# GRU plus mixture-of-experts kernel in raw Bass: gate-bias preparation and start-up loads reworked, per-piece weight semaphores, final output block stored in two halves

A Trainium2 kernel in raw Bass, reviewed for correctness before it was run.

## The reference

~~~python
import numpy as np
import jax
import jax.numpy as jnp
def _softmax(x, axis=-1):
    return jax.nn.softmax(x, axis=axis)
def _gelu(x):
    return jax.nn.gelu(x, approximate=True)
def _silu(x):
    return jax.nn.silu(x)
def _sigmoid(x):
    return jax.nn.sigmoid(x)
def _layernorm(x, axis=-1, eps=1e-05):
    m = jnp.mean(x, axis=axis, keepdims=True)
    v = jnp.var(x, axis=axis, keepdims=True)
    return (x - m) / jnp.sqrt(v + eps)
def _scatter_add(tgt, idx, src, axis=0):
    return tgt.at[idx].add(src)
def _segment_sum(src, seg, n):
    return jax.ops.segment_sum(src, seg, n)
kernel_name = 'mk_adaln_ffn_d1_seqx_r4_f74301'
def setup_inputs(seed: int=0):
    np.random.seed(seed)
    _w = jnp.asarray
    def _rec_inputs():
        import jax
        import jax.numpy as jnp
        _rk = jax.random.key(seed)
        x = -1.394e-06 + 0.9999 * jax.random.normal(jax.random.fold_in(_rk, 1), (16, 256, 512), jnp.float32)
        _lenS = 256 - jax.random.randint(jax.random.fold_in(_rk, 7), (16,), 0, max(1, 256 // 4) + 1, jnp.int32)
        _lenS2 = 256 - jax.random.randint(jax.random.fold_in(_rk, 8), (16,), 0, max(1, 256 // 4) + 1, jnp.int32)
        cond_2048 = -0.00499425 + 1.0058 * jax.random.normal(jax.random.fold_in(_rk, 11), (16, 512), jnp.float32)
        return (x, cond_2048)
    x, cond_2048 = _rec_inputs()
    def _L0_cond_setup():
        import jax, jax.numpy as jnp
        import numpy as np
        B, T, D = (16, 128, 512)
        key = jax.random.key(seed)
        k0, k1, k2, k3 = jax.random.split(key, 4)
        scale = 1.0 / np.sqrt(D)
        return {'initial_state': jax.random.normal(k0, (B, D), jnp.float32), 'inputs': jax.random.normal(k1, (B, T, D), jnp.float32), 'W_ih': jax.random.normal(k2, (D, 3 * D), jnp.float32) * scale, 'W_hh': jax.random.normal(k3, (D, 3 * D), jnp.float32) * scale, 'b_ih': jnp.zeros((3 * D,), jnp.float32), 'b_hh': jnp.zeros((3 * D,), jnp.float32)}
    _L0_cond_all = _L0_cond_setup()
    _L0_cond_in = {k: v for k, v in _L0_cond_all.items() if k in ('W_ih', 'W_hh', 'b_ih', 'b_hh')}
    del _L0_cond_all
    def _L0_ffn_setup():
        import jax, jax.numpy as jnp
        import numpy as np
        IN_F, OUT_F = (512, 512)
        N_EXPERTS, RANK, TOP_K = (8, 128, 2)
        key = jax.random.key(seed)
        k_x, k_r, k_a, k_b = jax.random.split(key, 4)
        hidden_states = jax.random.normal(k_x, (4, 1024, IN_F), dtype=jnp.float32)
        router_w = jax.random.normal(k_r, (IN_F, N_EXPERTS), dtype=jnp.float32) * IN_F ** (-0.5)
        Wa = jax.random.normal(k_a, (N_EXPERTS, IN_F, RANK), dtype=jnp.float32) * IN_F ** (-0.5)
        Wb = jax.random.normal(k_b, (N_EXPERTS, RANK, OUT_F), dtype=jnp.float32) * RANK ** (-0.5)
        return {'hidden_states': hidden_states, 'router_w': router_w, 'Wa': Wa, 'Wb': Wb}
    _L0_ffn_all = _L0_ffn_setup()
    _L0_ffn_in = {k: v for k, v in _L0_ffn_all.items() if k in ('router_w', 'Wa', 'Wb')}
    del _L0_ffn_all
    return {'x': x, 'cond_2048': cond_2048, 'L0_cond_W_ih': _L0_cond_in['W_ih'], 'L0_cond_W_hh': _L0_cond_in['W_hh'], 'L0_cond_b_ih': _L0_cond_in['b_ih'], 'L0_cond_b_hh': _L0_cond_in['b_hh'], 'L0_ffn_router_w': _L0_ffn_in['router_w'], 'L0_ffn_Wa': _L0_ffn_in['Wa'], 'L0_ffn_Wb': _L0_ffn_in['Wb']}
def reference(x, cond_2048, L0_cond_W_ih, L0_cond_W_hh, L0_cond_b_ih, L0_cond_b_hh, L0_ffn_router_w, L0_ffn_Wa, L0_ffn_Wb):
    import jax
    import jax.numpy as jnp
    def _L0_cond_ref(initial_state, inputs, W_ih, W_hh, b_ih, b_hh):
        import jax, jax.numpy as jnp
        import numpy as np
        B, T, D = (16, 128, 512)
        def cell(h, x):
            gi = x @ W_ih + b_ih
            gh = h @ W_hh + b_hh
            i_r, i_z, i_n = jnp.split(gi, 3, axis=-1)
            h_r, h_z, h_n = jnp.split(gh, 3, axis=-1)
            r = jax.nn.sigmoid(i_r + h_r)
            z = jax.nn.sigmoid(i_z + h_z)
            n = jnp.tanh(i_n + r * h_n)
            h_new = (1.0 - z) * n + z * h
            return (h_new, h_new)
        xs = jnp.swapaxes(inputs, 0, 1)
        _, hs = jax.lax.scan(cell, initial_state, xs)
        return jnp.swapaxes(hs, 0, 1)
    def _L0_ffn_ref(hidden_states, router_w, Wa, Wb):
        import jax, jax.numpy as jnp
        import numpy as np
        IN_F, OUT_F = (512, 512)
        N_EXPERTS, RANK, TOP_K = (8, 128, 2)
        B, S, D = hidden_states.shape
        x = hidden_states.reshape(-1, D)
        norm = jnp.maximum(jnp.linalg.norm(x, axis=-1, keepdims=True), 1e-12)
        router_logits = x / norm @ router_w
        routing_weights = jax.nn.softmax(router_logits.astype(jnp.float32), axis=-1)
        rw, selected_experts = jax.lax.top_k(routing_weights, TOP_K)
        rw = rw / jnp.sum(rw, axis=-1, keepdims=True)
        rw = rw.astype(hidden_states.dtype)
        combine = jnp.sum(jax.nn.one_hot(selected_experts, N_EXPERTS, dtype=rw.dtype) * rw[..., None], axis=1)
        out = jnp.zeros((x.shape[0], OUT_F), dtype=hidden_states.dtype)
        for e in range(N_EXPERTS):
            out = out + combine[:, e, None] * (x @ Wa[e] @ Wb[e])
        return out.reshape(B, S, OUT_F)
    x = x + _L0_ffn_ref(_L0_cond_ref(cond_2048, x, L0_cond_W_ih, L0_cond_W_hh, L0_cond_b_ih, L0_cond_b_hh), L0_ffn_router_w, L0_ffn_Wa, L0_ffn_Wb)
    return x
_drawn_inputs = setup_inputs
def setup_inputs(seed=0):
    import zlib
    import numpy as np
    out = dict(_drawn_inputs(seed))
    spreads = {'L0_cond_b_ih': (0.0, 0.1), 'L0_cond_b_hh': (0.0, 0.1)}
    factors = {}
    for name, (base, spread) in spreads.items():
        noise = np.random.default_rng([zlib.crc32(name.encode()), seed]).standard_normal(out[name].shape)
        drawn = base * np.exp(spread * noise) if base else spread * noise
        out[name] = jnp.asarray(drawn.astype(out[name].dtype))
    for name, factor in factors.items():
        out[name] = (out[name] * factor).astype(out[name].dtype)
    return out
~~~

## The kernel before

This version passed the check below.

Parts that the change does not touch are left out, as marked.

~~~python
from contextlib import ExitStack
import concourse.bass as bass
from concourse import mybir
F32 = mybir.dt.float32
F16 = mybir.dt.float16
U32 = mybir.dt.uint32
ALU = mybir.AluOpType
ACT = mybir.ActivationFunctionType
P = 128
PART_SCALE = 128.0
PROD_SCALE = PART_SCALE * PART_SCALE
TERMS = ((0, 0), (0, 1), (1, 0))
NORM_FLOOR = 1e-12
HN, RG, ZG = 0, 1, 2
def wait(eng, sem, value):
    if value > 0:
        eng.wait_ge(sem, value)
def gru_moe_kernel(nc, x, cond, W_ih, W_hh, b_ih, b_hh, router_w, Wa, Wb, out):
    B, T, D = x.shape
    NE, _, R = Wa.shape
    K = D // P
    S = P // B
    NB = T // S
    DOWN, UP, ADD = S + 4, S + 5, S + 5
    AHEAD = 3
    FIRST = 3
# ... lines 27 to 29 left out
    with ExitStack() as ctx:
        def sb(name, shape, dt=F32):
            return ctx.enter_context(nc.sbuf_tensor(name, shape, dt))
        def ps(name, shape):
            return ctx.enter_context(nc.psum_tensor(name, shape, F32))
        def sem(name):
            return ctx.enter_context(nc.semaphore(name))
# ... lines 37 to 44 left out
        whh = sb("whh", [P, 2, K, K, 3 * P], F16)
        wx = sb("wx", [P, 2, K, K, 2 * P], F16)
        win = sb("win", [P, 2, K, K, P], F16)
        wa = sb("wa", [P, 2, K, NE, R], F16)
        wb = sb("wb", [P, 2, NE, D], F16)
        rw = sb("rw", [P, 2, K, NE], F16)
        bias_h = sb("bias_h", [P, 3, P])
        bias_i = sb("bias_i", [P, 3, P])
        bias_s = sb("bias_s", [P, 3, P])
        bias_hi = sb("bias_hi", [P, 3, P], F16)
        bias_own = sb("bias_own", [P, 3, P], F16)
        bias_row = sb("bias_row", [P, 3, P], F16)
        bias_sums = sb("bias_sums", [P, 2 * P])
        scale_rows = sb("scale_rows", [P, K, 32], F16)
        low_row = sb("low_row", [P, 1])
        step_rows = sb("step_rows", [P, 2])
        bias_n = sb("bias_n", [P, 32])
        bias_n_turned = sb("bias_n_turned", [P, 32])
        bias_n_scaled = sb("bias_n_scaled", [P, K])
        ones = sb("ones", [P, 1])
        root_pow = sb("root_pow", [P, 1])
# ... lines 66 to 69 left out
        XIN, XS = 5, 3
# ... lines 71 to 77 left out
        HB = 3
# ... lines 79 to 116 left out
        LAST = T - DOWN
        last_y, last_o = [zbank, ybank], [obank] + pairs + gates
        first_banks = [obank, ybank, obank]
        def n_at(b, m):
            return (nbank, obank, zbank, nbank)[m] if b == 0 else nbank
        def y_at(m):
            return ybank if m < LAST else last_y[(m - LAST) % 2]
        def o_at(m):
            return obank if m < LAST else last_o[(m - LAST) % len(last_o)]
        consts_ready = sem("consts_ready")
        cond_loaded = sem("cond_loaded")
        bias_loaded = sem("bias_loaded")
        bias_step = sem("bias_step")
        bias_done = sem("bias_done")
        bias_kept = sem("bias_kept")
        bias_put = sem("bias_put")
        whh_loaded = [sem(f"whh{k}_loaded") for k in range(K)]
        wih_loaded = [sem(f"wih{k}_loaded") for k in range(K)]
        wa_loaded, wb_loaded, rw_loaded = sem("wa_loaded"), sem("wb_loaded"), sem("rw_loaded")
        hi_split = sem("hi_split")
        win_hi_split = sem("win_hi_split")
        win_scaled = sem("win_scaled")
        win_split = sem("win_split")
        weights_split = sem("weights_split")
        xin_loaded = [sem(f"xin{i}_loaded") for i in range(2)]
        first_loaded = [sem(f"first{b}_loaded") for b in range(FIRST)]
        first_turned = sem("first_turned")
        ident_step = sem("ident_step")
# ... lines 145 to 182 left out
        y32_ready = sem("y32_ready")
        ylo_ready = sem("ylo_ready")
        last_ylo_ready = sem("last_ylo_ready")
        o_done = sem("o_done")
        acc_done = sem("acc_done")
        out_sent = sem("out_sent")
        N_CONST = 22
        SQ_STEPS, TOP_STEPS, RN_STEPS, COMB_STEPS = 2, 2, 2, 4
        SPLITS = []
        def split_ih(k):
            for g in range(2):
                src = wih32[:, k, g, :].rearrange("p (j c) -> p j c", j=K)
                parts = [wx[:, p, k, :, g * P:(g + 1) * P] for p in range(2)]
                SPLITS.append((wih_loaded[k], 16, src, parts[0], [(src, parts[0], parts[1])]))
        def split_hh(k):
            for g, col in ((0, RG), (1, ZG), (2, HN)):
                src = whh32[:, k, g, :, :]
                parts = [whh[:, p, k, :, col * P:(col + 1) * P] for p in range(2)]
                SPLITS.append((whh_loaded[k], 16 * K, src, parts[0], [(src, parts[0], parts[1])]))
        def win_parts(k):
            rows = wih32[:, k, 2, :].rearrange("p (j m c) -> p j m c", m=K, c=32)
            return rows, [win[:, p, k, :, :].rearrange("p m (j c) -> p j m c", c=32) for p in range(2)]
        for k in range(K):
            split_ih(k)
        N_IH_SPLITS = len(SPLITS)
        for k in range(K):
            split_hh(k)
        N_GRU_SPLITS = len(SPLITS)
        def split_wb(e):
            src = wb32[:, e, :]
            SPLITS.append((wb_loaded, 16, src, wb[:, 0, e, :], [(src, wb[:, 0, e, :], wb[:, 1, e, :])]))
        def split_wa(half):
            of = slice(half * NE // 2, (half + 1) * NE // 2)
            for k in range(K):
                src = wa32[k][:, of, :]
                parts = [wa[:, p, k, of, :] for p in range(2)]
                SPLITS.append((wa_loaded, 16 * K * K, src, parts[0], [(src, parts[0], parts[1])]))
        LATE = 2
        SPLITS.append((rw_loaded, 16 * K, rw32[:, :, :], rw[:, 0, :, :],
                       [(rw32[:, :, :], rw[:, 0, :, :], rw[:, 1, :, :])]))
        N_RW_SPLITS = len(SPLITS)
        wb_split_at, wa_split_at = {}, {}
        for half in range(2):
            if half:
                split_wa(0)
                wa_split_at[0] = len(SPLITS)
# ... lines 229 to 235 left out
        X_AT = 5
# ... lines 237 to 240 left out
        def _(sp):
            def load_x(b):
                wait(sp, acc_done, (b - XIN) * NE + 1)
                loaded = first_loaded[b] if b < FIRST else xin_loaded[b % 2]
                sp.dma_start(xin[:, b % XIN, :], x_blocks[b]).then_inc(loaded, 16)
            def turn_x(b):
                sp.wait_ge(xlo_ready, b + 1)
                wait(sp, pair_done, S // 2 * (b - XS + 1))
                wait(sp, gi_done, K * (b - XS + 1))
                for part in range(2):
                    sp.dma_start_transpose(xs[:, b % XS, part, :, :], xh[:, b % 2, part, :]).then_inc(x_turned[b % 2], 16)
            def store(f):
                sp.wait_ge(acc_done, (f + 1) * NE)
                sp.dma_start(out_blocks[f], outb[:, :]).then_inc(out_sent, 16)
            def load_hh(k):
                for j in range(K):
                    d0 = j * P + k * 32
                    sp.dma_start(whh32[32 * j:32 * j + 32, k, :, :, :].rearrange("p g j c -> p (g j c)"),
                                 W_hh[d0:d0 + 32, :]).then_inc(whh_loaded[k], 16)
            def load_wa(k):
                for j in range(K):
                    d0 = j * P + k * 32
                    sp.dma_start(wa32[k][32 * j:32 * j + 32, :, :],
                                 Wa[:, d0:d0 + 32, :].rearrange("e p r -> p e r")).then_inc(wa_loaded, 16)
            load_x(0)
            sp.wait_ge(consts_ready, 2)
            for j in range(K):
                sp.dma_start(cond_sb[32 * j:32 * j + B, :], cond[:, j * P:(j + 1) * P]).then_inc(cond_loaded, 16)
                for tile, vector in ((bias_h, b_hh), (bias_i, b_ih)):
                    sp.dma_start(tile[32 * j:32 * j + 2, :, :],
                                 vector.rearrange("(o g j c) -> j o g c", o=1, g=3, j=K)[j].broadcast_to([2, 3, P])
                                 ).then_inc(bias_loaded, 16)
                n0 = 2 * D + j * P
                sp.dma_start(bias_n[32 * j:32 * j + K, :], b_ih[n0:n0 + P].rearrange("(m c) -> m c", c=32)
                             ).then_inc(bias_loaded, 16)
            load_x(1)
            for k in range(K):
                load_hh(k)
            load_x(2)
            for k in range(K):
                sp.dma_start(rw32[:, k, :], router_w.rearrange("(j k c) e -> k j c e", j=K, k=K)[k]
                             ).then_inc(rw_loaded, 16)
            sp.wait_ge(weights_split, splits_before(N_IH_SPLITS))
            sp.wait_ge(win_split, K)
            sp.dma_start(wb32, Wb.rearrange("e r n -> r e n")).then_inc(wb_loaded, 16)
            load_wa(0)
            load_wa(1)
            load_x(3)
            sp.wait_ge(weights_split, splits_before(N_GRU_SPLITS))
            load_wa(2)
            load_wa(3)
            for i in range(NB + 2):
                if i >= 2:
                    store(i - 2)
                if i + 4 < NB:
                    load_x(i + 4)
                if i + 3 < NB:
                    turn_x(i + 3)
            sp.wait_ge(out_sent, 16 * NB)
        @block.gpsimd
        def _(pool):
            nc.gpsimd.memset(cond_sb[:, :], 0.0).then_inc(consts_ready, 1)
            nc.gpsimd.memset(bias_h[:, :, :], 0.0)
            nc.gpsimd.memset(bias_i[:, :, :], 0.0)
            nc.gpsimd.memset(bias_n[:, :], 0.0).then_inc(consts_ready, 1)
            nc.gpsimd.memset(st[:, :, :], 0.0).then_inc(consts_ready, 1)
            nc.gpsimd.memset(ones[:, :], 1.0).then_inc(consts_ready, 1)
            nc.gpsimd.memset(scale_rows[:, :, :], 0.0).then_inc(consts_ready, 1)
            nc.gpsimd.memset(root_pow[:, :], -0.5).then_inc(consts_ready, 1)
            nc.gpsimd.iota(expert_no[:, :], pattern=[[1, NE]], base=0, channel_multiplier=0,
                           allow_small_or_imprecise_dtypes=True).then_inc(consts_ready, 1)
            nc.gpsimd.memset(low_row[:, :], 1.0).then_inc(consts_ready, 1)
            nc.gpsimd.memset(step_rows[:, 0:1], 0.0).then_inc(consts_ready, 1)
            nc.gpsimd.memset(step_rows[:, 1:2], 1.0).then_inc(consts_ready, 1)
            nc.gpsimd.iota(col_less_row[:, :], pattern=[[1, P]], base=0, channel_multiplier=-1,
                           allow_small_or_imprecise_dtypes=True).then_inc(ident_step, 1)
            pool.wait_ge(ident_step, 1)
            nc.gpsimd.tensor_scalar(ident[:, :], col_less_row[:, :], 0.0, None, ALU.is_equal).then_inc(ident_step, 1)
            pool.wait_ge(ident_step, 2)
            pool.wait_ge(consts_ready, 10)
            for j in range(K):
                own = slice(32 * j, 32 * j + B)
                nc.gpsimd.memset(low_row[32 * j:32 * j + 1, :], 0.0)
                nc.gpsimd.memset(scale_rows[32 * j:32 * j + 2, j, :], PART_SCALE).then_inc(consts_ready, 1)
                nc.gpsimd.memset(step_rows[own, 0:1], 1.0).then_inc(consts_ready, 1)
                nc.gpsimd.memset(step_rows[own, 1:2], 0.0).then_inc(consts_ready, 1)
            def split_win(k):
                pool.wait_ge(win_hi_split, k + 1)
                pool.wait_ge(win_scaled, k + 1)
                hi, lo = win_parts(k)[1]
                nc.gpsimd.tensor_tensor(lo, x128[:, :].rearrange("p (j m c) -> p j m c", m=K, c=32), hi, ALU.subtract
                                        ).then_inc(win_split, 1)
            def split_x(b, half, n):
                of = slice(half * D // 2, (half + 1) * D // 2)
                pool.wait_ge(xhi_ready, b + 1)
                pool.wait_ge(x_scaled, b - 2)
                pool.wait_ge(both_parts_ready, 2 * (n + 2))
                low = nc.gpsimd.tensor_tensor(xh[:, b % 2, 1, of], x128[:, of], xh[:, b % 2, 0, of], ALU.subtract)
                if half:
                    low.then_inc(xlo_ready, 1)
            def fold_squares(f, n):
                pool.wait_ge(sq_ready, f + 1)
                if n < T:
                    pool.wait_ge(both_parts_ready, 2 * (n + 2))
                nc.gpsimd.tensor_tensor(sq2[:, :], sq[:, 0:2 * P], sq[:, 2 * P:4 * P], ALU.add).then_inc(sq_step, 1)
            def add_squares(f, n):
                pool.wait_ge(sq_step, f * SQ_STEPS + 1)
                wait(pool, logits_done, f)
                if n < T:
                    pool.wait_ge(both_parts_ready, 2 * (n + 2))
                nc.gpsimd.tensor_tensor(sqs[:, :], sq2[:, 0:P], sq2[:, P:2 * P], ALU.add).then_inc(sq_step, 1)
            def low_y(m):
                pool.wait_ge(yhi_ready, m + 1)
                pool.wait_ge(y32_ready, m + 1)
                wait(pool, o_done, m - 1)
                nc.gpsimd.tensor_tensor(y[:, m % 2, 1, :], y32[:, :], y[:, m % 2, 0, :], ALU.subtract
                                        ).then_inc(ylo_ready, 1)
            def invert_norm(f):
                r0, most = f * RN_STEPS, NORM_FLOOR * PROD_SCALE
                pool.wait_ge(router_read, f + 1)
                nc.gpsimd.tensor_scalar(normf[:, :], router[:, NE:NE + 1], PROD_SCALE, most * most, ALU.mult, ALU.max
                                        ).then_inc(rnorm_step, 1)
                pool.wait_ge(rnorm_step, r0 + 1)
                wait(pool, wt_ready, f)
                nc.gpsimd.tensor_tensor(rnorm[:, :], normf[:, :], root_pow[:, :], ALU.pow).then_inc(rnorm_step, 1)
            def gaps(f):
                pool.wait_ge(top_step, f * TOP_STEPS + 1)
                wait(pool, wt_ready, f)
                nc.gpsimd.tensor_tensor(gap[:, 0:1], top[:, 0:1], top[:, 1:2], ALU.subtract).then_inc(gap_ready, 1)
                nc.gpsimd.tensor_tensor(gap[:, 1:2], top[:, 1:2], top[:, 0:1], ALU.subtract).then_inc(gap_ready, 1)
                pool.wait_ge(top_step, (f + 1) * TOP_STEPS)
                nc.gpsimd.tensor_copy(top_no[:, :], top_at[:, :]).then_inc(gap_ready, 1)
            def combine(f):
                c0 = f * COMB_STEPS
                pool.wait_ge(wt_ready, f + 1)
                nc.gpsimd.tensor_scalar(wts[:, :], wt[:, :], 1 / PROD_SCALE, None, ALU.mult).then_inc(comb_step, 1)
                pool.wait_ge(comb_step, c0 + 1)
                pool.wait_ge(gap_ready, 3 * (f + 1))
                for t in range(2):
                    nc.gpsimd.tensor_scalar(pick[:, t, :], expert_no[:, :], top_no[:, t:t + 1], wts[:, t:t + 1],
                                            ALU.is_equal, ALU.mult).then_inc(comb_step, 1)
                pool.wait_ge(comb_step, c0 + 3)
                wait(pool, acc_done, f * NE)
                nc.gpsimd.tensor_tensor(comb[:, :], pick[:, 0, :], pick[:, 1, :], ALU.add).then_inc(comb_step, 1)
            for k in range(K):
                split_win(k)
            def beside(n):
                i, s = n // S, n % S
                if s == 1 and 1 <= i:
                    fold_squares(i - 1, n)
                if s == 2 and 1 <= i:
                    add_squares(i - 1, n)
                if s in (0, 4) and 1 <= i and i + 2 < NB:
                    split_x(i + 2, s // 4, n)
                if 0 <= n - DOWN:
# ... lines 396 to 404 left out
            add_squares(NB - 1, T)
            invert_norm(NB - 1)
            gaps(NB - 1)
            combine(NB - 1)
        @block.scalar
        def _(act):
            for k in range(K):
                act.dma_start(wih32[:, k, :, :].rearrange("p g n -> p (g n)"), W_ih[k * P:(k + 1) * P, :]
                              ).then_inc(wih_loaded[k], 16)
            def split_win(k):
                rows, (hi, _) = win_parts(k)
                act.wait_ge(wih_loaded[k], 16)
                nc.scalar.activation(hi, rows, ACT.Copy, scale=PART_SCALE).then_inc(win_hi_split, 1)
                wait(act, win_split, k)
                nc.scalar.activation(x128[:, :], wih32[:, k, 2, :], ACT.Copy, scale=PART_SCALE).then_inc(win_scaled, 1)
            def split_weights(n):
                loaded, count, src, hi, _ = SPLITS[n]
                act.wait_ge(loaded, count)
                nc.scalar.activation(hi, src, ACT.Copy, scale=PART_SCALE).then_inc(hi_split, 1)
            def split_first(b):
                act.wait_ge(first_turned, b + 1)
                nc.scalar.activation(xs[:, b, 0, :, :].rearrange("p k t -> p (k t)"), first_banks[b][:, :], ACT.Copy,
                                     scale=PART_SCALE).then_inc(xhi_ready, 1)
            def split_x(b):
                act.wait_ge(xin_loaded[b % 2], 16 * ((b - FIRST) // 2 + 1))
# ... lines 430 to 432 left out
            def scale_x(b):
                wait(act, xlo_ready, b)
                act.wait_ge(win_split, K)
                nc.scalar.activation(x128[:, :], xin[:, b % XIN, :], ACT.Copy, scale=PART_SCALE).then_inc(x_scaled, 1)
            def seed(n):
                q = n % 2
# ... lines 439 to 464 left out
            def gru_step(n):
                act.wait_ge(rh_summed, n + 1)
                nc.scalar.activation(rr[:, :], pre[:, RG, :, :].rearrange("p k b -> p (k b)"), ACT.Sigmoid,
                                     scale=1 / PROD_SCALE).then_inc(r_ready, 1)
                act.wait_ge(z_summed, n + 1)
                zpre = pre[:, ZG, :, :].rearrange("p k b -> p (k b)")
                nc.scalar.activation(zz[:, :, :].rearrange("p k b -> p (k b)"), zpre, ACT.Sigmoid,
                                     scale=1 / PROD_SCALE).then_inc(z_ready, 1)
                nc.scalar.activation(omz[:, :], zpre, ACT.Sigmoid, scale=-1 / PROD_SCALE)
                act.wait_ge(npre_ready, n + 1)
                nc.scalar.activation(nn[:, :], npre[:, :, :].rearrange("p k b -> p (k b)"), ACT.Tanh,
                                     scale=1 / PROD_SCALE).then_inc(n_ready, 1)
                if n + 1 < T:
                    seed_z(n + 1)
# ... lines 479 to 534 left out
            def last_experts():
                square(NB - 1)
                for m in range(LAST, T):
                    split_y(m)
                    if m in (LAST, LAST + 1):
                        gather_states(NB - 1, m - LAST)
                    if m == LAST + 3:
                        read_router(NB - 1)
                    if m == LAST + 4:
                        weigh(NB - 1)
            act.wait_ge(consts_ready, 4)
            nc.scalar.activation(table_use[:, :], ones[:, :], ACT.Sigmoid)
            split_first(0)
            for k in range(K):
                split_weights(2 * k)
                split_weights(2 * k + 1)
                split_win(k)
            for n in range(N_IH_SPLITS, N_GRU_SPLITS):
                split_weights(n)
                if n == N_IH_SPLITS + 2:
                    split_first(1)
                if n == N_IH_SPLITS + 3:
                    act.wait_ge(bias_step, 2)
                    add_gi_bias(0, 0)
                    add_gi_bias(0, 1)
                    add_gi_bias(0, 2)
                    keep_biases()
            add_gi_bias(0, 3)
            copy_high(-1)
            act.wait_ge(consts_ready, N_CONST)
            act.wait_ge(primed, 2)
            seed(0)
# ... lines 567 to 575 left out
        def _(dve):
            def split_first(b):
                hi, lo = [xs[:, b, part, :, :].rearrange("p k t -> p (k t)") for part in range(2)]
                dve.wait_ge(xhi_ready, b + 1)
                nc.vector.scalar_tensor_tensor(out=lo, in0=first_banks[b][:, :], scalar=PART_SCALE, in1=hi,
                                               op0=ALU.mult, op1=ALU.subtract).then_inc(xlo_ready, 1)
            def split_weights(n):
                dve.wait_ge(hi_split, n + 1)
                for src, hi, lo in SPLITS[n][4]:
                    nc.vector.scalar_tensor_tensor(out=lo, in0=src, scalar=PART_SCALE, in1=hi, op0=ALU.mult,
                                                   op1=ALU.subtract).then_inc(weights_split, 1)
            def prepare_bias():
                dve.wait_ge(bias_loaded, 16 * 3 * K)
                nc.vector.transpose(bias_n_turned[:, :], bias_n[:, :]).then_inc(bias_step, 1)
                dve.wait_ge(bias_step, 1)
                nc.vector.tensor_scalar(bias_n_scaled[:, :], bias_n_turned[:, 0:K], PROD_SCALE, None, ALU.mult
                                        ).then_inc(bias_step, 1)
                nc.vector.tensor_tensor(bias_s[:, RG:ZG + 1, :], bias_h[:, 0:2, :], bias_i[:, 0:2, :], ALU.add
                                        ).then_inc(bias_step, 1)
                nc.vector.tensor_copy(bias_s[:, HN, :], bias_h[:, 2, :]).then_inc(bias_step, 1)
                dve.wait_ge(bias_step, 4)
                nc.vector.tensor_scalar(bias_hi[:, :, :], bias_s[:, :, :], PART_SCALE, None, ALU.mult
                                        ).then_inc(bias_step, 1)
                dve.wait_ge(bias_step, 5)
                dve.wait_ge(consts_ready, N_CONST)
                nc.vector.tensor_scalar(bias_own[:, :, :], bias_hi[:, :, :], low_row[:, :], None, ALU.mult
                                        ).then_inc(bias_step, 1)
                dve.wait_ge(bias_step, 6)
                nc.vector.scalar_tensor_tensor(out=bias_row[:, :, :].rearrange("p g c -> p (g c)"),
                                               in0=bias_s[:, :, :].rearrange("p g c -> p (g c)"), scalar=PART_SCALE,
                                               in1=bias_own[:, :, :].rearrange("p g c -> p (g c)"),
                                               op0=ALU.mult, op1=ALU.subtract).then_inc(bias_step, 1)
            def high_low(n):
                dve.wait_ge(h_ready, n + 2)
                nc.vector.tensor_tensor(hparts[:, past(n), :, n % S, B:2 * B], hist[:, past(n), :, n % S, :],
                                        st[:, :, 0:B], ALU.subtract).then_inc(both_parts_ready, 1)
            def prepare_state():
                dve.wait_ge(cond_loaded, 16 * K)
                nc.vector.transpose(cond_t[:, :, :].rearrange("p k c -> p (k c)"), cond_sb[:, :]).then_inc(cond_turned, 1)
                dve.wait_ge(cond_turned, 1)
                nc.vector.tensor_scalar(hist[:, past(-1), :, S - 1, :], cond_t[:, :, 0:B], PART_SCALE, None, ALU.mult
                                        ).then_inc(h_ready, 1)
                dve.wait_ge(h_ready, 1)
                dve.wait_ge(primed, 2)
                nc.vector.tensor_copy(st[:, :, 0:B], hist[:, past(-1), :, S - 1, :]).then_inc(hhi_ready, 1)
                dve.wait_ge(hhi_ready, 1)
                high_low(-1)
            def gru_step(n):
# ... lines 624 to 628 left out
                nc.vector.tensor_tensor(pre[:, 0:2, :, :].rearrange("p g k b -> p (g k) b"), tr[:, 0:2 * K, 0:B],
                                        tr[:, 0:2 * K, B:2 * B], ALU.add).then_inc(rh_summed, 1)
                dve.wait_ge(z_done, n + 1)
                nc.vector.transpose(tr[:, 2 * K:3 * K, :].rearrange("p k c -> p (k c)"), zbank[:, 0:P]
                                    ).then_inc(z_turned, 1)
                dve.wait_ge(z_turned, n + 1)
                nc.vector.tensor_tensor(pre[:, ZG, :, :], tr[:, 2 * K:3 * K, 0:B], tr[:, 2 * K:3 * K, B:2 * B],
                                        ALU.add).then_inc(z_summed, 1)
                dve.wait_ge(r_ready, n + 1)
                nc.vector.tensor_tensor(rhn[:, :, :].rearrange("p k b -> p (k b)"), rr[:, :],
                                        pre[:, HN, :, :].rearrange("p k b -> p (k b)"), ALU.mult).then_inc(rhn_ready, 1)
                if n % S == 0:
                    dve.wait_ge(gi_ready, K * (n // S + 1))
                dve.wait_ge(rhn_ready, n + 1)
                nc.vector.tensor_tensor(npre[:, :, :], rhn[:, :, :], gi_n[:, n // S % 2, :, n % S * B:(n % S + 1) * B],
                                        ALU.add).then_inc(npre_ready, 1)
                dve.wait_ge(z_ready, n + 1)
                nc.vector.tensor_tensor(v[:, :, :], zz[:, :, :], hist[:, past(n - 1), :, (n - 1) % S, :], ALU.mult)
                dve.wait_ge(n_ready, n + 1)
                nc.vector.scalar_tensor_tensor(out=u[:, :], in0=nn[:, :], scalar=PART_SCALE, in1=omz[:, :],
                                               op0=ALU.mult, op1=ALU.mult).then_inc(u_ready, 1)
                dve.wait_ge(u_ready, n + 1)
                uu = u[:, :].rearrange("p (k b) -> p k b", b=B)
                nc.vector.tensor_tensor(st[:, :, 0:B], uu, v[:, :, :], ALU.add).then_inc(hhi_ready, 1)
                nc.vector.tensor_tensor(hist[:, past(n), :, n % S, :], uu, v[:, :, :], ALU.add).then_inc(h_ready, 1)
                high_low(n)
            def rank_experts(f):
                dve.wait_ge(router_read, f + 1)
                wait(dve, gap_ready, 3 * f)
                nc.vector.max(top[:, :], router[:, 0:NE]).then_inc(top_step, 1)
                dve.wait_ge(top_step, f * TOP_STEPS + 1)
                nc.vector.max_index(top_at[:, :], top[:, :], router[:, 0:NE]).then_inc(top_step, 1)
            def split_y(m):
                dve.wait_ge(yhi_ready, m + 1)
# ... lines 663 to 665 left out
            def add_expert(m):
                f, e = m // NE, m % NE
                dve.wait_ge(o_done, m + 1)
                if e == 0:
                    dve.wait_ge(comb_step, (f + 1) * COMB_STEPS)
                if e == NE - 1:
                    wait(dve, out_sent, 16 * f)
                wait(dve, acc_done, m)
                nc.vector.scalar_tensor_tensor(out=(outb if e == NE - 1 else acc)[:, :], in0=o_at(m)[:, :],
                                               scalar=comb[:, e:e + 1],
                                               in1=(xin[:, f % XIN, :] if e == 0 else acc[:, :]),
                                               op0=ALU.mult, op1=ALU.add).then_inc(acc_done, 1)
            def beside(n):
                i, s = n // S, n % S
                if 0 <= n - ADD < T:
# ... lines 681 to 707 left out
        def _(pe):
            def turned(b, k, part):
                return xs[:, b % XS, part, k, :]
            def turn_first(b):
# ... lines 712 to 714 left out
                for k in range(K):
                    mm = nc.tensor.transpose(first_banks[b][:, k * P:(k + 1) * P], xin[:, b, k * P:(k + 1) * P],
                                             ident[:, :])
                mm.then_inc(first_turned, 1)
            def wait_turned(b):
                if b < FIRST:
                    pe.wait_ge(xlo_ready, b + 1)
                else:
                    pe.wait_ge(x_turned[b % 2], 32 * ((b - FIRST) // 2 + 1))
            def pair_part(p, half):
                bank, b, t0 = pairs[p % 2], 2 * p // S, 2 * p % S * B
                if half == 0:
# ... lines 727 to 730 left out
                for k in (2 * half, 2 * half + 1):
                    for ph, pw in TERMS:
                        for j in range(K):
                            mm = nc.tensor.matmul(bank[32 * j:32 * j + 32, P:3 * P], turned(b, k, ph)[:, t0:t0 + 2 * B],
                                                  wx[:, pw, k, j, :], start=False, stop=(k == K - 1),
                                                  skip_group_check=True)
                if half:
                    mm.then_inc(pair_done, 1)
            def put_first_biases():
                pe.wait_ge(bias_step, 7)
                for bank in pairs:
                    for j in range(K):
                        mm = nc.tensor.matmul(bank[32 * j:32 * j + 32, 0:3 * P], scale_rows[:, j, :],
                                              bias_row[:, :, :].rearrange("p g c -> p (g c)"), start=True, stop=True,
                                              skip_group_check=True)
                mm.then_inc(bias_done, 1)
            def n_part(b, m, half):
                for i in range(6 * half, 6 * half + 6):
                    k, (ph, pw) = i // len(TERMS), TERMS[i % len(TERMS)]
                    if i == 0:
                        wait_turned(b)
                        if b or m == K - 1:
                            pe.wait_ge(gi_ready, K * b + m if b else 1)
                    if b >= 2 and m == 2 and i == 0:
                        pe.wait_ge(router_read, b - 1)
                    mm = nc.tensor.matmul(n_at(b, m)[:, 0:P], win[:, pw, k, m, :], turned(b, k, ph),
                                          start=(i == 0), stop=(i == 11), skip_group_check=True)
                if half:
                    mm.then_inc(gi_done, 1)
            def state_part(n):
                g = gates[n % 2]
# ... lines 762 to 771 left out
                for k in range(K):
                    for j in range(K):
                        mm = nc.tensor.matmul(g[32 * j:32 * j + 32, 0:2 * P], prior[:, k, :], whh[:, 0, k, j, 0:2 * P],
                                              start=False, stop=(k == K - 1), skip_group_check=True)
                mm.then_inc(rh_done, 1)
                pe.wait_ge(z_seeded, n + 1)
                for k in range(K):
# ... lines 779 to 781 left out
                for k in range(K):
                    for j in range(K):
                        mm = nc.tensor.matmul(zbank[32 * j:32 * j + 32, 0:P], prior[:, k, :],
                                              whh[:, 0, k, j, 2 * P:3 * P], start=False, stop=(k == K - 1),
                                              skip_group_check=True)
                mm.then_inc(z_done, 1)
            def route(f):
                if f == 0:
                    pe.wait_ge(weights_split, splits_before(N_RW_SPLITS))
                if f == NB - 2:
                    pe.wait_ge(gi_ready, K * NB)
                wait(pe, router_read, f)
                pe.wait_ge(sq_step, (f + 1) * SQ_STEPS)
# ... lines 795 to 798 left out
                for k in range(K):
                    for ph, pw in TERMS:
                        mm = nc.tensor.matmul(nbank[:, P:P + NE], hf[:, ph, k, :], rw[:, pw, k, :], start=(n == 0),
                                              stop=(n == 3 * K - 1), skip_group_check=True)
                        n += 1
                mm.then_inc(logits_done, 1)
            def expert_down(m):
                f, e = m // NE, m % NE
# ... lines 807 to 818 left out
                for k in range(K):
                    for ph, pw in TERMS:
# ... lines 821 to 823 left out
                        n += 1
                mm.then_inc(y_done, 1)
            def expert_up(m):
                if m < LAST:
# ... lines 828 to 830 left out
                if m <= LAST:
                    wait(pe, acc_done, m)
                elif m < LAST + len(last_o):
                    pe.wait_ge(seeded, T)
                    pe.wait_ge(z_turned, T)
                    pe.wait_ge(rh_turned, T)
                else:
                    pe.wait_ge(acc_done, m - len(last_o) + 1)
                if m in wb_split_at:
                    pe.wait_ge(weights_split, splits_before(wb_split_at[m]))
                for n, (ph, pw) in enumerate(TERMS):
                    mm = nc.tensor.matmul(o_at(m)[:, :], y[:, m % 2, ph, :], wb[:, pw, m % NE, :],
                                          start=(n == 0), stop=(n == 2))
                mm.then_inc(o_done, 1)
            def beside(n):
                i, s = n // S, n % S
# ... lines 847 to 858 left out
            def last_experts():
                expert_down(LAST)
                expert_down(LAST + 1)
                for m in range(LAST - 1, T):
# ... lines 863 to 865 left out
                    if m == LAST + 1:
                        route(NB - 1)
            pe.wait_ge(consts_ready, N_CONST)
            zeros = st[:, :, :].rearrange("p k c -> p (k c)")
            for g in gates:
                for c in range(2):
                    mm = nc.tensor.matmul(g[:, c * P:(c + 1) * P], zeros, zeros, start=(c == 0), stop=(c == 1),
                                          skip_group_check=True)
                mm.then_inc(primed, 1)
            pe.wait_ge(ident_step, 2)
            turn_first(0)
# ... lines 877 to 891 left out
_INS = ['x', 'cond_2048', 'L0_cond_W_ih', 'L0_cond_W_hh', 'L0_cond_b_ih', 'L0_cond_b_hh', 'L0_ffn_router_w',
        'L0_ffn_Wa', 'L0_ffn_Wb']
def kernel(**inputs):
# ... lines 895 to 899 left out
    for name in _INS:
        a = np.ascontiguousarray(inputs[name])
        arrays[f"in_{name}"] = a
        args.append(nc.dram_tensor(f"in_{name}", a.shape, mybir.dt.from_np(a.dtype), kind="ExternalInput").ap())
    shape = inputs['x'].shape
    args.append(nc.dram_tensor("out_0", shape, F32, kind="ExternalOutput").ap())
# ... lines 906 to 908 left out
~~~

## The change

The change shortens the start and the tail of the kernel. Gate biases are summed on GpSimd and spread over the pair banks by one fp32 matmul per bank, which replaces the fp16 high/low rows built on VectorE. The recurrent-weight loads are shared between the SP and ACT queues, and the expert weights get a semaphore per piece so that splitting can begin before everything has arrived. The last expert's accumulation and store run in two column halves, so that the first store overlaps the second add.

~~~diff
--- before.py
+++ after.py
@@ -50,14 +50,10 @@
         rw = sb("rw", [P, 2, K, NE], F16)
         bias_h = sb("bias_h", [P, 3, P])
         bias_i = sb("bias_i", [P, 3, P])
         bias_s = sb("bias_s", [P, 3, P])
-        bias_hi = sb("bias_hi", [P, 3, P], F16)
-        bias_own = sb("bias_own", [P, 3, P], F16)
-        bias_row = sb("bias_row", [P, 3, P], F16)
         bias_sums = sb("bias_sums", [P, 2 * P])
-        scale_rows = sb("scale_rows", [P, K, 32], F16)
-        low_row = sb("low_row", [P, 1])
+        spread_rows = sb("spread_rows", [P, P])
         step_rows = sb("step_rows", [P, 2])
         bias_n = sb("bias_n", [P, 32])
         bias_n_turned = sb("bias_n_turned", [P, 32])
         bias_n_scaled = sb("bias_n_scaled", [P, K])
@@ -125,15 +121,19 @@
             return obank if m < LAST else last_o[(m - LAST) % len(last_o)]
         consts_ready = sem("consts_ready")
         cond_loaded = sem("cond_loaded")
         bias_loaded = sem("bias_loaded")
+        bias_n_loaded = sem("bias_n_loaded")
+        bias_n_step = sem("bias_n_step")
         bias_step = sem("bias_step")
         bias_done = sem("bias_done")
         bias_kept = sem("bias_kept")
         bias_put = sem("bias_put")
         whh_loaded = [sem(f"whh{k}_loaded") for k in range(K)]
         wih_loaded = [sem(f"wih{k}_loaded") for k in range(K)]
-        wa_loaded, wb_loaded, rw_loaded = sem("wa_loaded"), sem("wb_loaded"), sem("rw_loaded")
+        wa_loaded = [sem(f"wa{k}_loaded") for k in range(K)]
+        wb_loaded = [sem(f"wb{half}_loaded") for half in range(2)]
+        rw_loaded = sem("rw_loaded")
         hi_split = sem("hi_split")
         win_hi_split = sem("win_hi_split")
         win_scaled = sem("win_scaled")
         win_split = sem("win_split")
@@ -185,9 +185,11 @@
         last_ylo_ready = sem("last_ylo_ready")
         o_done = sem("o_done")
         acc_done = sem("acc_done")
         out_sent = sem("out_sent")
-        N_CONST = 22
+        last_half_done = sem("last_half_done")
+        last_half_sent = sem("last_half_sent")
+        N_CONST = 17
         SQ_STEPS, TOP_STEPS, RN_STEPS, COMB_STEPS = 2, 2, 2, 4
         SPLITS = []
         def split_ih(k):
             for g in range(2):
@@ -201,23 +203,26 @@
                 SPLITS.append((whh_loaded[k], 16 * K, src, parts[0], [(src, parts[0], parts[1])]))
         def win_parts(k):
             rows = wih32[:, k, 2, :].rearrange("p (j m c) -> p j m c", m=K, c=32)
             return rows, [win[:, p, k, :, :].rearrange("p m (j c) -> p j m c", c=32) for p in range(2)]
+        def hh_piece(k, j):
+            d0 = j * P + k * 32
+            return whh32[32 * j:32 * j + 32, k, :, :, :].rearrange("p g j c -> p (g j c)"), W_hh[d0:d0 + 32, :]
         for k in range(K):
             split_ih(k)
         N_IH_SPLITS = len(SPLITS)
         for k in range(K):
             split_hh(k)
         N_GRU_SPLITS = len(SPLITS)
         def split_wb(e):
             src = wb32[:, e, :]
-            SPLITS.append((wb_loaded, 16, src, wb[:, 0, e, :], [(src, wb[:, 0, e, :], wb[:, 1, e, :])]))
+            SPLITS.append((wb_loaded[e // (NE // 2)], 16, src, wb[:, 0, e, :], [(src, wb[:, 0, e, :], wb[:, 1, e, :])]))
         def split_wa(half):
             of = slice(half * NE // 2, (half + 1) * NE // 2)
             for k in range(K):
                 src = wa32[k][:, of, :]
                 parts = [wa[:, p, k, of, :] for p in range(2)]
-                SPLITS.append((wa_loaded, 16 * K * K, src, parts[0], [(src, parts[0], parts[1])]))
+                SPLITS.append((wa_loaded[k], 16 * K, src, parts[0], [(src, parts[0], parts[1])]))
         LATE = 2
         SPLITS.append((rw_loaded, 16 * K, rw32[:, :, :], rw[:, 0, :, :],
                        [(rw32[:, :, :], rw[:, 0, :, :], rw[:, 1, :, :])]))
         N_RW_SPLITS = len(SPLITS)
@@ -250,40 +255,44 @@
                 for part in range(2):
                     sp.dma_start_transpose(xs[:, b % XS, part, :, :], xh[:, b % 2, part, :]).then_inc(x_turned[b % 2], 16)
             def store(f):
                 sp.wait_ge(acc_done, (f + 1) * NE)
-                sp.dma_start(out_blocks[f], outb[:, :]).then_inc(out_sent, 16)
-            def load_hh(k):
-                for j in range(K):
-                    d0 = j * P + k * 32
-                    sp.dma_start(whh32[32 * j:32 * j + 32, k, :, :, :].rearrange("p g j c -> p (g j c)"),
-                                 W_hh[d0:d0 + 32, :]).then_inc(whh_loaded[k], 16)
+                if f < NB - 1:
+                    sp.dma_start(out_blocks[f], outb[:, :]).then_inc(out_sent, 16)
+                else:
+                    sp.dma_start(out_blocks[f, :, :, 0:D // 2], outb[:, 0:D // 2]).then_inc(out_sent, 16)
+            def load_hh(k, j):
+                to, rows = hh_piece(k, j)
+                sp.dma_start(to, rows).then_inc(whh_loaded[k], 16)
             def load_wa(k):
                 for j in range(K):
                     d0 = j * P + k * 32
                     sp.dma_start(wa32[k][32 * j:32 * j + 32, :, :],
-                                 Wa[:, d0:d0 + 32, :].rearrange("e p r -> p e r")).then_inc(wa_loaded, 16)
+                                 Wa[:, d0:d0 + 32, :].rearrange("e p r -> p e r")).then_inc(wa_loaded[k], 16)
             load_x(0)
             sp.wait_ge(consts_ready, 2)
             for j in range(K):
                 sp.dma_start(cond_sb[32 * j:32 * j + B, :], cond[:, j * P:(j + 1) * P]).then_inc(cond_loaded, 16)
                 for tile, vector in ((bias_h, b_hh), (bias_i, b_ih)):
-                    sp.dma_start(tile[32 * j:32 * j + 2, :, :],
-                                 vector.rearrange("(o g j c) -> j o g c", o=1, g=3, j=K)[j].broadcast_to([2, 3, P])
-                                 ).then_inc(bias_loaded, 16)
+                    sp.dma_start(tile[32 * j:32 * j + 1, :, :],
+                                 vector.rearrange("(o g j c) -> j o g c", o=1, g=3, j=K)[j]).then_inc(bias_loaded, 16)
                 n0 = 2 * D + j * P
                 sp.dma_start(bias_n[32 * j:32 * j + K, :], b_ih[n0:n0 + P].rearrange("(m c) -> m c", c=32)
-                             ).then_inc(bias_loaded, 16)
+                             ).then_inc(bias_n_loaded, 16)
             load_x(1)
             for k in range(K):
-                load_hh(k)
-            load_x(2)
+                load_hh(k, 0)
+                load_hh(k, 1)
             for k in range(K):
                 sp.dma_start(rw32[:, k, :], router_w.rearrange("(j k c) e -> k j c e", j=K, k=K)[k]
                              ).then_inc(rw_loaded, 16)
+            load_x(2)
             sp.wait_ge(weights_split, splits_before(N_IH_SPLITS))
             sp.wait_ge(win_split, K)
-            sp.dma_start(wb32, Wb.rearrange("e r n -> r e n")).then_inc(wb_loaded, 16)
+            sp.wait_ge(whh_loaded[K - 1], 16 * K)
+            for half in range(2):
+                of = slice(half * NE // 2, (half + 1) * NE // 2)
+                sp.dma_start(wb32[:, of, :], Wb[of, :, :].rearrange("e r n -> r e n")).then_inc(wb_loaded[half], 16)
             load_wa(0)
             load_wa(1)
             load_x(3)
             sp.wait_ge(weights_split, splits_before(N_GRU_SPLITS))
@@ -296,33 +305,32 @@
                     load_x(i + 4)
                 if i + 3 < NB:
                     turn_x(i + 3)
             sp.wait_ge(out_sent, 16 * NB)
+            sp.wait_ge(last_half_sent, 16)
         @block.gpsimd
         def _(pool):
             nc.gpsimd.memset(cond_sb[:, :], 0.0).then_inc(consts_ready, 1)
             nc.gpsimd.memset(bias_h[:, :, :], 0.0)
             nc.gpsimd.memset(bias_i[:, :, :], 0.0)
             nc.gpsimd.memset(bias_n[:, :], 0.0).then_inc(consts_ready, 1)
             nc.gpsimd.memset(st[:, :, :], 0.0).then_inc(consts_ready, 1)
             nc.gpsimd.memset(ones[:, :], 1.0).then_inc(consts_ready, 1)
-            nc.gpsimd.memset(scale_rows[:, :, :], 0.0).then_inc(consts_ready, 1)
+            nc.gpsimd.memset(spread_rows[:, :], 0.0).then_inc(consts_ready, 1)
             nc.gpsimd.memset(root_pow[:, :], -0.5).then_inc(consts_ready, 1)
             nc.gpsimd.iota(expert_no[:, :], pattern=[[1, NE]], base=0, channel_multiplier=0,
                            allow_small_or_imprecise_dtypes=True).then_inc(consts_ready, 1)
-            nc.gpsimd.memset(low_row[:, :], 1.0).then_inc(consts_ready, 1)
             nc.gpsimd.memset(step_rows[:, 0:1], 0.0).then_inc(consts_ready, 1)
             nc.gpsimd.memset(step_rows[:, 1:2], 1.0).then_inc(consts_ready, 1)
             nc.gpsimd.iota(col_less_row[:, :], pattern=[[1, P]], base=0, channel_multiplier=-1,
                            allow_small_or_imprecise_dtypes=True).then_inc(ident_step, 1)
             pool.wait_ge(ident_step, 1)
             nc.gpsimd.tensor_scalar(ident[:, :], col_less_row[:, :], 0.0, None, ALU.is_equal).then_inc(ident_step, 1)
             pool.wait_ge(ident_step, 2)
-            pool.wait_ge(consts_ready, 10)
+            pool.wait_ge(consts_ready, 9)
             for j in range(K):
                 own = slice(32 * j, 32 * j + B)
-                nc.gpsimd.memset(low_row[32 * j:32 * j + 1, :], 0.0)
-                nc.gpsimd.memset(scale_rows[32 * j:32 * j + 2, j, :], PART_SCALE).then_inc(consts_ready, 1)
+                nc.gpsimd.memset(spread_rows[32 * j:32 * j + 1, 32 * j:32 * j + 32], PROD_SCALE)
                 nc.gpsimd.memset(step_rows[own, 0:1], 1.0).then_inc(consts_ready, 1)
                 nc.gpsimd.memset(step_rows[own, 1:2], 0.0).then_inc(consts_ready, 1)
             def split_win(k):
                 pool.wait_ge(win_hi_split, k + 1)
@@ -381,10 +389,16 @@
                                             ALU.is_equal, ALU.mult).then_inc(comb_step, 1)
                 pool.wait_ge(comb_step, c0 + 3)
                 wait(pool, acc_done, f * NE)
                 nc.gpsimd.tensor_tensor(comb[:, :], pick[:, 0, :], pick[:, 1, :], ALU.add).then_inc(comb_step, 1)
+            def add_biases():
+                pool.wait_ge(bias_loaded, 16 * 2 * K)
+                nc.gpsimd.tensor_tensor(bias_s[:, RG:ZG + 1, :], bias_h[:, 0:2, :], bias_i[:, 0:2, :], ALU.add
+                                        ).then_inc(bias_step, 1)
+                nc.gpsimd.tensor_copy(bias_s[:, HN, :], bias_h[:, 2, :]).then_inc(bias_step, 1)
             for k in range(K):
                 split_win(k)
+            add_biases()
             def beside(n):
                 i, s = n // S, n % S
                 if s == 1 and 1 <= i:
                     fold_squares(i - 1, n)
@@ -410,8 +424,12 @@
         def _(act):
             for k in range(K):
                 act.dma_start(wih32[:, k, :, :].rearrange("p g n -> p (g n)"), W_ih[k * P:(k + 1) * P, :]
                               ).then_inc(wih_loaded[k], 16)
+            for k in range(K):
+                for j in (2, 3):
+                    to, rows = hh_piece(k, j)
+                    act.dma_start(to, rows).then_inc(whh_loaded[k], 16)
             def split_win(k):
                 rows, (hi, _) = win_parts(k)
                 act.wait_ge(wih_loaded[k], 16)
                 nc.scalar.activation(hi, rows, ACT.Copy, scale=PART_SCALE).then_inc(win_hi_split, 1)
@@ -541,8 +559,10 @@
                     if m == LAST + 3:
                         read_router(NB - 1)
                     if m == LAST + 4:
                         weigh(NB - 1)
+                act.wait_ge(last_half_done, 1)
+                act.dma_start(out_blocks[NB - 1, :, :, D // 2:D], outb[:, D // 2:D]).then_inc(last_half_sent, 16)
             act.wait_ge(consts_ready, 4)
             nc.scalar.activation(table_use[:, :], ones[:, :], ACT.Sigmoid)
             split_first(0)
             for k in range(K):
@@ -553,9 +573,9 @@
                 split_weights(n)
                 if n == N_IH_SPLITS + 2:
                     split_first(1)
                 if n == N_IH_SPLITS + 3:
-                    act.wait_ge(bias_step, 2)
+                    act.wait_ge(bias_n_step, 2)
                     add_gi_bias(0, 0)
                     add_gi_bias(0, 1)
                     add_gi_bias(0, 2)
                     keep_biases()
@@ -584,28 +604,13 @@
                 for src, hi, lo in SPLITS[n][4]:
                     nc.vector.scalar_tensor_tensor(out=lo, in0=src, scalar=PART_SCALE, in1=hi, op0=ALU.mult,
                                                    op1=ALU.subtract).then_inc(weights_split, 1)
             def prepare_bias():
-                dve.wait_ge(bias_loaded, 16 * 3 * K)
-                nc.vector.transpose(bias_n_turned[:, :], bias_n[:, :]).then_inc(bias_step, 1)
-                dve.wait_ge(bias_step, 1)
+                dve.wait_ge(bias_n_loaded, 16 * K)
+                nc.vector.transpose(bias_n_turned[:, :], bias_n[:, :]).then_inc(bias_n_step, 1)
+                dve.wait_ge(bias_n_step, 1)
                 nc.vector.tensor_scalar(bias_n_scaled[:, :], bias_n_turned[:, 0:K], PROD_SCALE, None, ALU.mult
-                                        ).then_inc(bias_step, 1)
-                nc.vector.tensor_tensor(bias_s[:, RG:ZG + 1, :], bias_h[:, 0:2, :], bias_i[:, 0:2, :], ALU.add
-                                        ).then_inc(bias_step, 1)
-                nc.vector.tensor_copy(bias_s[:, HN, :], bias_h[:, 2, :]).then_inc(bias_step, 1)
-                dve.wait_ge(bias_step, 4)
-                nc.vector.tensor_scalar(bias_hi[:, :, :], bias_s[:, :, :], PART_SCALE, None, ALU.mult
-                                        ).then_inc(bias_step, 1)
-                dve.wait_ge(bias_step, 5)
-                dve.wait_ge(consts_ready, N_CONST)
-                nc.vector.tensor_scalar(bias_own[:, :, :], bias_hi[:, :, :], low_row[:, :], None, ALU.mult
-                                        ).then_inc(bias_step, 1)
-                dve.wait_ge(bias_step, 6)
-                nc.vector.scalar_tensor_tensor(out=bias_row[:, :, :].rearrange("p g c -> p (g c)"),
-                                               in0=bias_s[:, :, :].rearrange("p g c -> p (g c)"), scalar=PART_SCALE,
-                                               in1=bias_own[:, :, :].rearrange("p g c -> p (g c)"),
-                                               op0=ALU.mult, op1=ALU.subtract).then_inc(bias_step, 1)
+                                        ).then_inc(bias_n_step, 1)
             def high_low(n):
                 dve.wait_ge(h_ready, n + 2)
                 nc.vector.tensor_tensor(hparts[:, past(n), :, n % S, B:2 * B], hist[:, past(n), :, n % S, :],
                                         st[:, :, 0:B], ALU.subtract).then_inc(both_parts_ready, 1)
@@ -670,8 +675,15 @@
                     dve.wait_ge(comb_step, (f + 1) * COMB_STEPS)
                 if e == NE - 1:
                     wait(dve, out_sent, 16 * f)
                 wait(dve, acc_done, m)
+                if m == T - 1:
+                    for n0 in (0, D // 2):
+                        of = slice(n0, n0 + D // 2)
+                        nc.vector.scalar_tensor_tensor(out=outb[:, of], in0=o_at(m)[:, of], scalar=comb[:, e:e + 1],
+                                                       in1=acc[:, of], op0=ALU.mult, op1=ALU.add
+                                                       ).then_inc(last_half_done if n0 else acc_done, 1)
+                    return
                 nc.vector.scalar_tensor_tensor(out=(outb if e == NE - 1 else acc)[:, :], in0=o_at(m)[:, :],
                                                scalar=comb[:, e:e + 1],
                                                in1=(xin[:, f % XIN, :] if e == 0 else acc[:, :]),
                                                op0=ALU.mult, op1=ALU.add).then_inc(acc_done, 1)
@@ -736,14 +748,12 @@
                                                   skip_group_check=True)
                 if half:
                     mm.then_inc(pair_done, 1)
             def put_first_biases():
-                pe.wait_ge(bias_step, 7)
+                pe.wait_ge(bias_step, 2)
                 for bank in pairs:
-                    for j in range(K):
-                        mm = nc.tensor.matmul(bank[32 * j:32 * j + 32, 0:3 * P], scale_rows[:, j, :],
-                                              bias_row[:, :, :].rearrange("p g c -> p (g c)"), start=True, stop=True,
-                                              skip_group_check=True)
+                    mm = nc.tensor.matmul(bank[:, 0:3 * P], spread_rows[:, :],
+                                          bias_s[:, :, :].rearrange("p g c -> p (g c)"), start=True, stop=True)
                 mm.then_inc(bias_done, 1)
             def n_part(b, m, half):
                 for i in range(6 * half, 6 * half + 6):
                     k, (ph, pw) = i // len(TERMS), TERMS[i % len(TERMS)]
~~~

## The check

The check is the build for the chip, then a run in the instruction-level simulator with its race detector on. The run must end, and the outputs must be finite and agree with the reference within bounds. The ways it can end:

A. it passes
B. a data race: two accesses to the same memory (SBUF, PSUM or DRAM) that nothing orders, a PSUM bank conflict among them
C. a semaphore race: a wait that different increments can meet, or an increment or clear that is not ordered with a wait and can change what the wait sees
D. deadlock or hang: instructions wait on each other for ever, whether the build finds the cycle, the simulator stops, or the run times out
E. NaN or inf turns up in an output or on the way
F. wrong values: finite, but they differ from the reference by more than the check allows
G. a read of memory that was never written or still holds another tile's data, or an access out of bounds
H. the build refuses the kernel: no space, an operand or instruction that the hardware rules do not allow, or a check of the builder such as low-precision accumulation
I. the chip stops the program with an error

## The review, before the run

The shapes give K=4, S=8, NB=32, T=256, NE=8.

**Constants.** `consts_ready` now counts cond_sb 1, bias_n 2, st 3, ones 4, spread_rows 5, root_pow 6, expert_no 7 and step_rows 8 and 9. This matches `pool.wait_ge(consts_ready, 9)`. The loop adds two per j, giving 17 = `N_CONST`. ACT's wait for 4 still covers `ones`, and SP's wait for 2 still covers the bias memsets. The second memset of `spread_rows` follows the wait for 9. It has no increment, but incrementing Pool memsets follow it, the pattern `low_row` already used. PE waits for `N_CONST` before priming, so `spread_rows` is ordered for it.

**Lost DVE wait.** `prepare_bias` no longer waits on `consts_ready`. In the code shown, that wait served `low_row`. Of the tiles that Pool fills under `consts_ready`, DVE overwrites `st`, and `prepare_state` still has `dve.wait_ge(primed, 2)`, which lies behind PE's wait for 17.

**Bias counts.** `bias_loaded` gets 2 x 4 x 16 = 128, and `add_biases` waits `16 * 2 * K` = 128. `bias_n_loaded` gets 64 and DVE waits for 64. `bias_step` reaches 2 from two Pool ops, and PE waits for 2. ACT's `add_gi_bias` now waits `bias_n_step` 2, the op that writes `bias_n_scaled`.

**Bias values.** Row 32j of `spread_rows` holds 16384 in columns 32j to 32j+31. Output row m is therefore 16384 times `bias_s[32*(m//32)]`, the same value the high and low rows gave. All other rows of both operands are zeroed, so no NaN enters. N=384 fp32 is 1536 bytes, inside one bank. `start=True` over 128 output rows sets the written bits of columns 0:384 in all four quadrants, as later `start=False` matmuls need. Each group opens and closes in one instruction, so dropping `skip_group_check` leaves no group open. No visible earlier step writes the pair banks.

**New dependency cycle?** PE's `put_first_biases` now depends on Pool finishing four `split_win` calls. Those need ACT's `split_win`, which needs only ACT's wait for `consts_ready` 4, `wih_loaded`, earlier `win_split` counts and `split_first(0)`. That last needs `turn_first(0)`, which PE issues before the hidden start-up lines. `keep_biases` comes after all four ACT `split_win` calls. No cycle closes.

**Recurrent weights.** `whh_loaded[k]` gets two DMAs from SP and two from ACT, 64 in all. Every wait asks for `16 * K` = 64, so no partial count can satisfy one. The pieces occupy disjoint partitions. SP's added wait on `whh_loaded[K - 1]` depends only on DMAs already issued.

**Expert weights.** Each `wa_loaded[k]` gets 4 x 16 = 64 and its splits wait for 64. Each `wb_loaded` half gets 16, and `e // (NE // 2)` selects the matching half. The waits that appear to protect reused staging (`splits_before(N_IH_SPLITS)`, `win_split`, `splits_before(N_GRU_SPLITS)`) remain.

**Tail.** At m=255, DVE waits `out_sent` 16 x 31 = 496, which stores 0 to 30 provide, and `acc_done` 255. The first half raises `acc_done` to 256, which releases SP's half store. The second raises `last_half_done`, which releases ACT's store. While SP's DMA reads columns 0:256 of `outb`, DVE writes 256:512. `out_sent` still totals 512, and SP also waits `last_half_sent` 16. PE's waits on `acc_done` stay below 256.

**Store shape.** `out_blocks[f, :, :, 0:D // 2]` must be four-dimensional, which fits the time-major block order. The input loads already use a row-strided SBUF slice, so the half-row slice brings no new kind of access.

**Least trust.** The two final stores are unordered DMAs whose DRAM ranges interleave, though their bytes are disjoint. A detector working on bounding ranges could complain; an exact one will not. After that come the hidden lines, which might still name a removed tile or a higher `bias_step`; nothing visible suggests it.

**Space and numerics.** SBUF use falls. The semaphores grow by eight. An fp32 product with a power of two loses nothing against the former fp16 pair.

Chances: A 88, B 3, C 2, D 2, E 0.5, F 1.5, G 1, H 1.5, I 0.5.

Forecast: A

## The result

The version passed the check. It also gave the right result on a Trainium2 chip.

## Why

The version passed the simulator check and gave the right result on a Trainium2 chip. No run with a part left out is shown, so the slips below were not run. They follow from the counts.

**Bias rows into PE.** The matmul contracts over all 128 rows, so every row of both operands must be written. `nc.gpsimd.memset(spread_rows[:, :], 0.0)` and the memsets of `bias_h` and `bias_i` do this. The 16384 blocks come only after `pool.wait_ge(consts_ready, 9)`, so they cannot be overtaken by the zeroing. The nine increments counted before it match. If the wait had stayed at 10, Pool would have waited for ever, because the remaining increments come from the loop behind it. If `N_CONST` had stayed at 22, the PE wait would never have been met, since the total is 9 + 2 * 4 = 17.

**Bias sum handed from Pool to PE.** The two ops of `add_biases` each raise `bias_step`, and `pe.wait_ge(bias_step, 2)` needs both. A wait of 1 would have left the HN third of `bias_s` unordered with the matmul. Splitting off `bias_n_step` matters as well. Had the transpose and scaling stayed on `bias_step`, VectorE and Pool would have raised one semaphore in no fixed order, and 2 would not have said which work was done.

**No cycle at start-up.** On ACT, `split_first(0)` comes first, then four `split_win` calls, then `keep_biases()`. On Pool, four `split_win` calls precede `add_biases()`. On PE, `turn_first(0)` comes straight after the `ident_step` wait, so ACT's first step can be met before Pool's sum is needed. The place where `put_first_biases` is called is not printed.

**Written bits.** One matmul with `start=True` over 128 output rows sets columns 0:384 in all four quadrants. The later `start=False` matmuls of `pair_part`, on columns P:3 * P, then add to the bias. The Trainium skill, "PSUM — Partial Sum Buffer", states that a matmul that starts a group clears the bits of the bank in the quadrants it writes and then sets those of its own columns.

**Loads on two queues.** `whh_loaded[k]` gets two DMAs from SP and two from ACT, 64 in all, and the split waits for `16 * K` = 64. Only the full total can meet it. `wa_loaded[k]` likewise receives and awaits 64. One shared `wa_loaded` with a threshold of 64 could have been met by increments from DMAs of several pieces.

**The last block.** DVE waits for `out_sent` 496, reached after stores 0 to 30, before it rewrites `outb`. The first half takes `acc_done` from 255 to 256 and frees SP. The second raises `last_half_done` and frees ACT. The two DMAs read disjoint columns and have separate completion semaphores. Had ACT's store also raised `out_sent`, the final wait for 512 could have been met by a mix of partial increments from both stores. `sp.wait_ge(last_half_sent, 16)` closes the other half.

**Not settled.** The address layout of the staging tiles is not printed. ACT now issues its pieces of `whh32` without SP's wait for `consts_ready`. What the added wait on `whh_loaded[K - 1]` protects, if it guards anything beyond the order of the loads, cannot be read from the visible lines. The pass shows that no conflict arose there.

## On a chip

A simulator pass leaves open how DMA pieces issued from two queues land in time and how precisely TensorE multiplies fp32 operands. The Trainium skill, "DMA: Bandwidth & Descriptors", says that only the full semaphore count means that all data has landed, and the waits here use full counts. Nothing shown describes the exactness of an fp32 matmul; the chip run with the right result is evidence only that it was close enough here.

## The review in hindsight

The forecast was right. The deciding steps were the recounts: `consts_ready` to 9 and then 17, `bias_step` to 2, 64 on each `whh_loaded` and `wa_loaded`, 16 on each `wb_loaded`, and 496 then 512 on `out_sent`. The check for a new cycle from PE through Pool's four `split_win` calls back to ACT also mattered, since moving the sum to Pool made PE wait on work that stands behind Pool's waits for ACT.

Two points were loose. The review calls the new bias "the same value the high and low rows gave". The old pair stored the remainder in fp16, so the two can differ slightly; the later remark that nothing is lost against the pair is nearer, though it takes the fp32 multiplication by a power of two to be exact, which nothing shown states for the chip. It also says ACT's share of `whh32` lands on disjoint partitions, but does not note that ACT issues those DMAs with no wait at all, where SP's loads came after `consts_ready` 2. That was worth naming as a doubt about storage. The concern over the interleaved DRAM ranges of the last two stores did not materialise.

## What to carry to other kernels

When work moves from one engine to another, recount every semaphore it raised and check that no remaining wait below the full total can be met by increments of two engines in an unknown order. Then walk the new engine's queue in code order to see what it must finish first, and whether any of that waits on the consumer. When a store or load is split over the SP and ACT queues, either give each piece its own semaphore or wait only for the full total of all the DMAs that may be raising the shared one by then.
